# Self-attention scores computed in pairs on the two halves of the TensorE rows, with a narrower spread-key tile and a reordered step plan

A Trainium2 kernel in raw Bass, reviewed for correctness before it was run.

## The reference

~~~python
import numpy as np
import jax
import jax.numpy as jnp
def _softmax(x, axis=-1):
    return jax.nn.softmax(x, axis=axis)
def _gelu(x):
    return jax.nn.gelu(x, approximate=True)
def _silu(x):
    return jax.nn.silu(x)
def _sigmoid(x):
    return jax.nn.sigmoid(x)
def _layernorm(x, axis=-1, eps=1e-05):
    m = jnp.mean(x, axis=axis, keepdims=True)
    v = jnp.var(x, axis=axis, keepdims=True)
    return (x - m) / jnp.sqrt(v + eps)
def _scatter_add(tgt, idx, src, axis=0):
    return tgt.at[idx].add(src)
def _segment_sum(src, seg, n):
    return jax.ops.segment_sum(src, seg, n)
kernel_name = 'mk_decoder_postln_d1_seqx_r4_defcd9'
def setup_inputs(seed: int=0):
    np.random.seed(seed)
    _w = jnp.asarray
    def _rec_inputs():
        import jax
        import jax.numpy as jnp
        _rk = jax.random.key(seed)
        x = -0.0002928 + 1 * jax.random.normal(jax.random.fold_in(_rk, 1), (16, 100, 256), jnp.float32)
        _lenS = 100 - jax.random.randint(jax.random.fold_in(_rk, 7), (16,), 0, max(1, 100 // 4) + 1, jnp.int32)
        _lenS2 = 361 - jax.random.randint(jax.random.fold_in(_rk, 8), (16,), 0, max(1, 361 // 4) + 1, jnp.int32)
        _ctx_1024P = jax.random.normal(jax.random.fold_in(_rk, 11), (16, 16, 256), jnp.float32)
        _ctx_1024c = jax.random.dirichlet(jax.random.fold_in(_rk, 511), 0.3 * jnp.ones((16,), jnp.float32), (16, 361))
        _ctx_1024t = jnp.einsum('bsk,bkd->bsd', _ctx_1024c, _ctx_1024P)
        _ctx_1024t = _ctx_1024t * jax.lax.rsqrt(jnp.mean(jnp.square(_ctx_1024t)) + 1e-12) * 0.953939
        ctx_1024 = -1.39393e-06 + 0.999914 * (_ctx_1024t + 0.3 * jax.random.normal(jax.random.fold_in(_rk, 611), (16, 361, 256), jnp.float32))
        return (x, ctx_1024, _lenS2)
    x, ctx_1024, _lenS2 = _rec_inputs()
    def _L0_attn_setup():
        import jax, jax.numpy as jnp
        import numpy as np
        D_MODEL = 256
        N_HEADS = 16
        HEAD_DIM = D_MODEL // N_HEADS
        SCALE = HEAD_DIM ** (-0.5)
        def apply_rotary(x):
            seq_len = x.shape[-2]
            freqs = 10000.0 ** (jnp.arange(0, HEAD_DIM, 2.0, dtype=jnp.float32) / HEAD_DIM)
            t = jnp.arange(seq_len, dtype=jnp.float32)
            angles = t[:, None] * freqs[None, :]
            sin = jnp.sin(angles)[None, None]
            cos = jnp.cos(angles)[None, None]
            x1, x2 = (x[..., ::2], x[..., 1::2])
            return jnp.concatenate([x1 * cos - x2 * sin, x2 * cos + x1 * sin], axis=-1)
        key = jax.random.key(seed)
        ks = jax.random.split(key, 5)
        B, T = (2, 512)
        std = D_MODEL ** (-0.5)
        return {'x': jax.random.normal(ks[0], (B, T, D_MODEL), dtype=jnp.float32), 'qkv_w': jax.random.normal(ks[1], (D_MODEL, 3 * D_MODEL), dtype=jnp.float32) * std, 'qkv_b': jnp.zeros((3 * D_MODEL,), dtype=jnp.float32), 'out_w': jax.random.normal(ks[2], (D_MODEL, D_MODEL), dtype=jnp.float32) * std, 'out_b': jnp.zeros((D_MODEL,), dtype=jnp.float32)}
    _L0_attn_all = _L0_attn_setup()
    _L0_attn_in = {k: v for k, v in _L0_attn_all.items() if k in ('qkv_w', 'qkv_b', 'out_w', 'out_b')}
    del _L0_attn_all
    def _L0_xattn_setup():
        import jax, jax.numpy as jnp
        import numpy as np
        import math
        B, S, DM, H, DK, DV = (2, 512, 256, 16, 64, 64)
        NEG = -1000000.0
        key = jax.random.key(seed)
        ks = jax.random.split(key, 12)
        inp = {'queries': jax.random.normal(ks[0], (B, S, DM), jnp.float32), 'keys': jax.random.normal(ks[1], (B, S, DM), jnp.float32), 'values': jax.random.normal(ks[2], (B, S, DM), jnp.float32), 'WQ': jax.random.normal(ks[3], (H, DM, DK), jnp.float32) / math.sqrt(DM), 'bQ': jax.random.normal(ks[4], (H, DK), jnp.float32) * 0.02, 'WK': jax.random.normal(ks[5], (H, DM, DK), jnp.float32) / math.sqrt(DM), 'bK': jax.random.normal(ks[6], (H, DK), jnp.float32) * 0.02, 'WV': jax.random.normal(ks[7], (H, DM, DV), jnp.float32) / math.sqrt(DM), 'bV': jax.random.normal(ks[8], (H, DV), jnp.float32) * 0.02, 'WO': jax.random.normal(ks[9], (H * DV, DM), jnp.float32) / math.sqrt(H * DV), 'bO': jax.random.normal(ks[10], (DM,), jnp.float32) * 0.02, 'source_seq_len': jax.random.randint(ks[11], (B,), 1, S + 1).astype(jnp.int64)}
        return inp
    _L0_xattn_all = _L0_xattn_setup()
    _L0_xattn_in = {k: v for k, v in _L0_xattn_all.items() if k in ('WQ', 'bQ', 'WK', 'bK', 'WV', 'bV', 'WO', 'bO')}
    del _L0_xattn_all
    def _L0_ffn_setup():
        import jax, jax.numpy as jnp
        import numpy as np
        B, S, D, E, F = (2, 512, 256, 14, 512)
        key = jax.random.key(seed)
        k = jax.random.split(key, 4)
        h = jax.random.normal(k[0], (B, S, D), dtype=jnp.float32)
        router_w = jax.random.normal(k[1], (D, E), dtype=jnp.float32) * 0.02
        w1 = jax.random.uniform(k[2], (E, D, F), dtype=jnp.float32, minval=-1.0, maxval=1.0) * float(np.sqrt(6.0 / D))
        w2 = jax.random.uniform(k[3], (E, F, D), dtype=jnp.float32, minval=-1.0, maxval=1.0) * float(np.sqrt(6.0 / F))
        b1 = jnp.zeros((E, F), dtype=jnp.float32)
        b2 = jnp.zeros((E, D), dtype=jnp.float32)
        return {'h': h, 'router_w': router_w, 'w1': w1, 'b1': b1, 'w2': w2, 'b2': b2}
    _L0_ffn_all = _L0_ffn_setup()
    _L0_ffn_in = {k: v for k, v in _L0_ffn_all.items() if k in ('router_w', 'w1', 'b1', 'w2', 'b2')}
    del _L0_ffn_all
    return {'x': x, 'ctx_1024': ctx_1024, '_lenS2': _lenS2, 'L0_attn_qkv_w': _L0_attn_in['qkv_w'], 'L0_attn_qkv_b': _L0_attn_in['qkv_b'], 'L0_attn_out_w': _L0_attn_in['out_w'], 'L0_attn_out_b': _L0_attn_in['out_b'], 'L0_xattn_WQ': _L0_xattn_in['WQ'], 'L0_xattn_bQ': _L0_xattn_in['bQ'], 'L0_xattn_WK': _L0_xattn_in['WK'], 'L0_xattn_bK': _L0_xattn_in['bK'], 'L0_xattn_WV': _L0_xattn_in['WV'], 'L0_xattn_bV': _L0_xattn_in['bV'], 'L0_xattn_WO': _L0_xattn_in['WO'], 'L0_xattn_bO': _L0_xattn_in['bO'], 'L0_ffn_router_w': _L0_ffn_in['router_w'], 'L0_ffn_w1': _L0_ffn_in['w1'], 'L0_ffn_b1': _L0_ffn_in['b1'], 'L0_ffn_w2': _L0_ffn_in['w2'], 'L0_ffn_b2': _L0_ffn_in['b2']}
def reference(x, ctx_1024, _lenS2, L0_attn_qkv_w, L0_attn_qkv_b, L0_attn_out_w, L0_attn_out_b, L0_xattn_WQ, L0_xattn_bQ, L0_xattn_WK, L0_xattn_bK, L0_xattn_WV, L0_xattn_bV, L0_xattn_WO, L0_xattn_bO, L0_ffn_router_w, L0_ffn_w1, L0_ffn_b1, L0_ffn_w2, L0_ffn_b2):
    import jax
    import jax.numpy as jnp
    def _L0_attn_ref(x, qkv_w, qkv_b, out_w, out_b):
        import jax, jax.numpy as jnp
        import numpy as np
        D_MODEL = 256
        N_HEADS = 16
        HEAD_DIM = D_MODEL // N_HEADS
        SCALE = HEAD_DIM ** (-0.5)
        def apply_rotary(x):
            seq_len = x.shape[-2]
            freqs = 10000.0 ** (jnp.arange(0, HEAD_DIM, 2.0, dtype=jnp.float32) / HEAD_DIM)
            t = jnp.arange(seq_len, dtype=jnp.float32)
            angles = t[:, None] * freqs[None, :]
            sin = jnp.sin(angles)[None, None]
            cos = jnp.cos(angles)[None, None]
            x1, x2 = (x[..., ::2], x[..., 1::2])
            return jnp.concatenate([x1 * cos - x2 * sin, x2 * cos + x1 * sin], axis=-1)
        B, T, D = x.shape
        qkv = x @ qkv_w + qkv_b
        q, k, v = jnp.split(qkv, 3, axis=-1)
        def to_heads(a):
            return a.reshape(B, T, N_HEADS, HEAD_DIM).transpose(0, 2, 1, 3)
        q, k, v = (to_heads(q), to_heads(k), to_heads(v))
        q = apply_rotary(q)
        k = apply_rotary(k)
        scores = jnp.einsum('bhqd,bhkd->bhqk', q, k) * SCALE
        weights = jax.nn.softmax(scores, axis=-1)
        attn = jnp.einsum('bhqk,bhkd->bhqd', weights, v)
        attn = attn.transpose(0, 2, 1, 3).reshape(B, T, D)
        return attn @ out_w + out_b
    def _L0_xattn_ref(queries, keys, values, WQ, bQ, WK, bK, WV, bV, WO, bO, source_seq_len):
        import jax, jax.numpy as jnp
        import numpy as np
        import math
        B, S, DM, H, DK, DV = (2, 512, 256, 16, 64, 64)
        NEG = -1000000.0
        Bq, Sq, _ = queries.shape
        Sk = keys.shape[1]
        Q = jnp.einsum('bsd,hdk->bhsk', queries, WQ) + bQ[None, :, None, :]
        K = jnp.einsum('btd,hdk->bhtk', keys, WK) + bK[None, :, None, :]
        V = jnp.einsum('btd,hdv->bhtv', values, WV) + bV[None, :, None, :]
        scores = jnp.einsum('bhsk,bhtk->bhst', Q, K) / math.sqrt(Q.shape[-1])
        causal_ok = jnp.arange(Sk)[None, :] <= jnp.arange(Sq)[:, None]
        pad_ok = jnp.arange(Sk)[None, :] < source_seq_len[:, None]
        allowed = causal_ok[None, None, :, :] & pad_ok[:, None, None, :]
        attn = jax.nn.softmax(jnp.where(allowed, scores, NEG), axis=-1)
        heads = jnp.einsum('bhst,bhtv->bhsv', attn, V)
        concat = heads.transpose(0, 2, 1, 3).reshape(Bq, Sq, -1)
        return concat @ WO + bO
    def _L0_ffn_ref(h, router_w, w1, b1, w2, b2):
        import jax, jax.numpy as jnp
        import numpy as np
        B, S, D, E, F = (2, 512, 256, 14, 512)
        Bb, Ss, Dd = h.shape
        x = h.reshape(-1, Dd)
        logits = x @ router_w
        assignments = jnp.argmax(logits, axis=-1)
        probs = jax.nn.softmax(logits, axis=-1)
        weights = jnp.take_along_axis(probs, assignments[:, None], axis=1)[:, 0]
        hid = jnp.einsum('nd,edf->nef', x, w1) + b1
        hid = jax.nn.gelu(hid, approximate=False)
        all_out = jnp.einsum('nef,efd->ned', hid, w2) + b2
        sel = jnp.take_along_axis(all_out, assignments[:, None, None], axis=1)[:, 0, :]
        moe_out = (sel * weights[:, None]).reshape(Bb, Ss, Dd)
        return moe_out
    x = _layernorm(x + _L0_attn_ref(x, L0_attn_qkv_w, L0_attn_qkv_b, L0_attn_out_w, L0_attn_out_b), axis=-1)
    x = _layernorm(x + _L0_xattn_ref(x, ctx_1024, ctx_1024, L0_xattn_WQ, L0_xattn_bQ, L0_xattn_WK, L0_xattn_bK, L0_xattn_WV, L0_xattn_bV, L0_xattn_WO, L0_xattn_bO, _lenS2), axis=-1)
    x = _layernorm(x + _L0_ffn_ref(x, L0_ffn_router_w, L0_ffn_w1, L0_ffn_b1, L0_ffn_w2, L0_ffn_b2), axis=-1)
    return x
_drawn_inputs = setup_inputs
def setup_inputs(seed=0):
    import zlib
    import numpy as np
    out = dict(_drawn_inputs(seed))
    spreads = {'L0_attn_qkv_b': (0.0, 0.1),
     'L0_attn_out_b': (0.0, 0.1),
     'L0_ffn_b1': (0.0, 0.669),
     'L0_ffn_b2': (0.0, 0.668)}
    factors = {'L0_xattn_bQ': 5.932, 'L0_xattn_bK': 8.0}
    for name, (base, spread) in spreads.items():
        noise = np.random.default_rng([zlib.crc32(name.encode()), seed]).standard_normal(out[name].shape)
        drawn = base * np.exp(spread * noise) if base else spread * noise
        out[name] = jnp.asarray(drawn.astype(out[name].dtype))
    for name, factor in factors.items():
        out[name] = (out[name] * factor).astype(out[name].dtype)
    return out
~~~

## The kernel before

This version passed the check below.

Parts that the change does not touch are left out, as marked.

~~~python
from contextlib import ExitStack
import numpy as np
import concourse.bass as bass
from concourse import mybir
F32 = mybir.dt.float32
F32R = mybir.dt.float32r
BF16 = mybir.dt.bfloat16
I32 = mybir.dt.int32
ALU = mybir.AluOpType
ACT = mybir.ActivationFunctionType
AX_X = mybir.AxisListType.X
B, T, D = 16, 100, 256
TK = 361
H = 16
HD = D // H
DK = 64
DC = H * DK
NE, F = 14, 512
P = 128
KC = D // P
GB = 4
NG = B // GB
GT = GB * T
UH = 4
UW = UH * T
UB = H // UH
NU = GB * UB
PAIRS = DC // P
EB = 6
MORE = (B * T - 1) // P
ET = -(-(NE + MORE) // EB)
SLOTS = 3
NEG = -1.0e6
EPS = 1e-5
OUT_OF_RANGE = 4096
class Signal:
# ... lines 37 to 40 left out
    def value(self, turn, name):
        return turn * self.count + self.place[name]
    def at(self, turn, name):
        return self.sem, self.value(turn, name)
    def end(self, turn):
        return self.sem, turn * self.count + self.count
    def mark(self, instruction, name):
        assert name in self.place, name
        instruction.then_inc(self.sem, 1)
class Banked:
    def __init__(self, sem, name, plan, first, bank_of):
        self.of_step = {}
        for own, kinds in (("self", OWN), ("rest", [k for k in PROJECTIONS if k not in OWN])):
            for p in range(2):
                steps = [s for s in plan if s[0] in kinds and bank_of[s] == p]
                steps = [s for s in first if s in steps] + [s for s in steps if s not in first]
                signal = Signal(sem(f"{name}_{own}{p}"), steps)
                for step in steps:
                    self.of_step[step] = signal
    def at(self, turn, step):
        return self.of_step[step].at(turn, step)
    def mark(self, instruction, step):
        self.of_step[step].mark(instruction, step)
    def ends(self, it, first):
        out = []
        for signal in dict.fromkeys(self.of_step.values()):
            ahead = [s for s in first if s in signal.place]
            out.append(signal.at(it + 1, ahead[-1]) if ahead else signal.end(it))
        return out
FIRST = [("xT", 0), ("qk", 0), ("rotary", 0), ("v", 0), ("qkT", 0), ("xT", 1)]
COPIED_BY_VECTOR = {9, 10, 12, 15, 16, 17, 18, 19, 20, 21, 28}
PLAN = [
    ('scores', 0), ('qk', 1), ('sums', 0),
    ('scores', 1),
    ('scores', 2), ('v', 1), ('turn', 0), ('rotary', 1), ('xT', 2), ('qkT', 1), ('sums', 1),
    ('scores', 3), ('cT', 0), ('sums', 2), ('sums', 3), ('pv', 0), ('qk', 2), ('turn', 1),
    ('scores', 4), ('rotary', 2), ('pv', 1), ('sums', 4), ('pv_out', 0), ('cT', 1), ('turn', 2),
    ('scores', 5), ('pv', 2), ('sums', 5), ('turn', 3),
    ('scores', 6), ('cT', 2), ('qkT', 2), ('pv_out', 1), ('pv', 3), ('turn', 4), ('sums', 6), ('v', 2),
    ('scores', 7), ('sums', 7), ('xT', 3), ('pv', 4), ('turn', 5),
    ('scores', 8), ('out', 0), ('qk', 3), ('sums', 8), ('cT', 3), ('pv', 5), ('turn', 6),
    ('scores', 9), ('K', 0), ('pv', 6), ('rotary', 3), ('turn', 7),
    ('scores', 10), ('sums', 9), ('qkT', 3), ('norm1', 0), ('turn', 8), ('pv_out', 2), ('sums', 10), ('pv_out', 3),
    ('K', 1),
    ('scores', 11), ('pv', 7), ('v', 3), ('turn', 9),
    ('scores', 12), ('out', 1), ('sums', 11), ('pv', 8), ('pv', 9), ('yT', 0), ('K', 2), ('norm1', 1), ('turn', 10),
    ('scores', 13), ('sums', 12), ('pv', 10), ('turn', 11), ('sums', 13), ('pv_out', 4), ('yT', 1), ('K', 3),
    ('scores', 14), ('pv', 11), ('turn', 12), ('pv_out', 5), ('K', 4), ('sums', 14),
    ('scores', 15), ('pv', 12), ('turn', 13), ('sums', 15), ('out', 2), ('V', 0, 0), ('turn', 14), ('norm1', 2),
    ('pv', 13), ('pv_out', 6), ('V', 0, 1), ('yT', 2), ('turn', 15), ('pv', 14), ('pv_out', 7), ('K', 5), ('pv', 15),
    ('V', 1, 0), ('out', 3), ('K', 6), ('norm1', 3), ('V', 1, 1), ('yT', 3), ('K', 7), ('Q', 0), ('Q', 1), ('Q', 2),
    ('Q', 3),
    ('scores', 16), ('Q', 4), ('Q', 5),
    ('scores', 17), ('Q', 6), ('sums', 16), ('Q', 7), ('sums', 17),
    ('scores', 18), ('turn', 16),
    ('scores', 19), ('sums', 18), ('turn', 17),
    ('scores', 20), ('pv', 16), ('sums', 19), ('turn', 18), ('pv_out', 8), ('pv', 17),
    ('scores', 21), ('turn', 19), ('sums', 20),
    ('scores', 22), ('sums', 21), ('pv', 18), ('V', 2, 0), ('pv_out', 9), ('sums', 22), ('pv', 19), ('turn', 20),
    ('scores', 23), ('turn', 21), ('sums', 23),
    ('scores', 24), ('wo', 0), ('sums', 24), ('pv', 20), ('norm2', 0), ('pv_out', 10), ('turn', 22),
    ('scores', 25), ('pv', 21), ('V', 2, 1), ('turn', 23),
    ('scores', 26), ('pv', 22), ('rT', 0), ('sums', 25), ('turn', 24), ('pv', 23), ('sums', 26),
    ('scores', 27), ('pv_out', 11), ('V', 3, 0), ('V', 3, 1),
    ('scores', 28), ('turn', 25), ('sums', 27), ('wo', 1), ('turn', 26), ('pv', 24), ('logits', 0), ('pv_out', 12),
    ('sums', 28), ('pv', 25),
    ('scores', 29), ('turn', 27),
    ('scores', 30), ('norm2', 1), ('pv', 26), ('sums', 29), ('pv', 27), ('turn', 28), ('pv_out', 13), ('sums', 30),
    ('scores', 31), ('pv', 28), ('sums', 31), ('turn', 29), ('rT', 1), ('wo', 2), ('turn', 30), ('pv_out', 14),
    ('xT', 0), ('pv', 29), ('turn', 31), ('norm2', 2), ('pv', 30), ('qk', 0), ('pv_out', 15), ('pv', 31),
    ('logits', 1), ('rotary', 0), ('rT', 2), ('wo', 3), ('v', 0), ('norm2', 3), ('logits', 2), ('qkT', 0), ('rT', 3),
    ('xT', 1), ('logits', 3),
]
def attention_plan(splits=()):
    steps = []
    for step in PLAN:
        steps.append(step)
        if step[0] == "sums" and step[1] + 1 in splits:
            steps.append(("split", EARLY_PIECES + splits.index(step[1] + 1)))
    return steps
PROJECTIONS = ("xT", "qk", "v", "qkT", "cT", "K", "out", "yT", "V", "Q", "wo", "rT", "logits")
OWN = ("xT", "qk", "v", "qkT")
EARLY_PIECES = 3
SPLIT_STEPS = (3, 4, 6, 7, 8, 11, 12, 13)
PIECES = {"qk": 2, "v": 2, "out": 3, "K": 5, "V": 7, "Q": 9, "wo": 11}
SPLIT = ("xT", "cT", "yT")
def post_ln_decoder(nc, x, ctx, lens, qkv_w, qkv_b, out_w, out_b, WQ, bQ, WK, bK, WV, bV, WO, bO,
                    router_w, w1, b1, w2, b2, out):
    freqs = np.power(np.float32(10000.0), np.arange(0, HD, 2, dtype=np.float32) / np.float32(HD)).astype(np.float32)
    angles = (np.arange(T, dtype=np.float32)[:, None] * freqs[None, :]).astype(np.float32)
    cos, sin = np.cos(angles).astype(np.float32), np.sin(angles).astype(np.float32)
    rotary_table = np.concatenate([cos, cos, -sin, sin], axis=1)
    later = (np.arange(T)[None, :] > np.arange(T)[:, None]).astype(np.float32)
    own_head = HD ** -0.5 * (np.arange(P)[:, None] // HD == np.arange(P // HD)[None, :]).astype(np.float32)
    def const(name, a):
        return nc.inline_tensor(np.ascontiguousarray(a, np.float32), name=name).ap()
    c_ident = const("c_ident", np.eye(P))
    c_rotary = const("c_rotary", rotary_table)
    c_later = const("c_later", later)
    c_iota = const("c_iota", np.tile(np.arange(P), (P, 1)))
    c_own = const("c_own", own_head)
    c_before = const("c_before", np.triu(np.ones((T, T)), 1))
    c_experts_before = const("c_experts_before", np.tile(np.triu(np.ones((NE, NE)), 1).T.reshape(1, -1), (P, 1)))
    c_token = const("c_token", np.tile(np.arange(T)[:, None], (1, 1)))
    c_batch = const("c_batch", np.tile(np.arange(B)[None, :], (T, 1)))
    c_filled = const("c_filled", np.tile(P * (1 + np.arange(MORE))[None, :], (P, 1)))
    ctx_mean = nc.dram_tensor("ctx_mean", [B, T, D], F32, kind="Internal").ap()
    rows = nc.dram_tensor("token_rows", [B * T, D], F32, kind="Internal").ap()
    plan, first = attention_plan(), FIRST
    first_turn_plan = attention_plan(splits=SPLIT_STEPS)
    last_turn_plan = [step for step in plan if step not in first]
    bank_of = {s: k % 2 for k, s in enumerate([s for s in plan if s[0] in PROJECTIONS])}
    bank_order = [[s for s in bank_of if bank_of[s] == p] for p in range(2)]
    top = ExitStack()
    with top:
        def sem(name):
            return top.enter_context(nc.semaphore(name))
        def psum(name, dt=F32):
            return top.enter_context(nc.psum_tensor(name, [P, 512], dt))
        def sb(name, shape, dt=F32, stack=top):
            return stack.enter_context(nc.sbuf_tensor(name, shape, dt))
        bank = [psum(f"bank{k}") for k in range(8)]
        ident = sb("ident", [P, P])
        iota = sb("iota", [P, P])
        half_power = sb("half_power", [P, 1])
        logits_all = sb("logits_all", [T, B, NE])
        att = ExitStack()
        with att:
            def ab(name, shape, dt=F32):
                return sb(name, shape, dt, att)
            Wqkv = [ab(f"Wqkv_{p}", [P, KC, 3 * D], F32R) for p in "hl"]
            Wout = [ab(f"Wout_{p}", [P, KC, D], F32R) for p in "hl"]
            WQs = [ab(f"WQ_{p}", [P, KC, DC], F32R) for p in "hl"]
            WKs = [ab(f"WK_{p}", [P, KC, DC], F32R) for p in "hl"]
            WVs = [ab(f"WV_{p}", [P, KC, DC], F32R) for p in "hl"]
            WOs = [ab(f"WO_{p}", [P, PAIRS, D], F32R) for p in "hl"]
            Wr = ab("Wr", [P, KC, NE])
            qkv_bias = ab("qkv_bias", [T, 3 * D])
            out_bias = ab("out_bias", [T, D])
            v_bias = ab("v_bias", [T, DC])
            o_bias = ab("o_bias", [T, D])
            q_bias = ab("q_bias", [P, PAIRS])
            q_bias_scaled = ab("q_bias_scaled", [P, PAIRS])
            k_bias = ab("k_bias", [P, PAIRS])
            rotary = ab("rotary", [T, 4 * (HD // 2)])
            later_sb = ab("later_sb", [T, T])
            own = ab("own", [P, P // HD])
            ident_neg = ab("ident_neg", [T, T], BF16)
            len_i = ab("len_i", [T, B], I32)
            len_f = ab("len_f", [T, B])
            mask_b = ab("mask_b", [T, GB, T], BF16)
            xs = ab("xs", [T, GB, D])
            cy = ab("cy", [T, GB, D])
            xT = [ab(f"xT_{p}", [P, KC, T], F32R) for p in "hl"]
            cT = [ab(f"cT_{p}", [P, KC, GT], F32R) for p in "hl"]
            yT = [ab(f"yT_{p}", [P, KC, GT], F32R) for p in "hl"]
            qk = ab("qk", [T, 2 * D])
            rot = ab("rot", [T, 2 * D])
            rot_b = ab("rot_b", [T, 2 * D])
            rT = ab("rT", [P, KC, T])
            qkT = ab("qkT", [P, 2, 2 * KC, T])
            kD = ab("kD", [P, 2, KC, P // HD, T])
            vS = ab("vS", [T, 2, H, 2 * HD])
            probs = ab("probs", [T, SLOTS, UW])
            probsT = ab("probsT", [T, 2, UW])
            neg_max = ab("neg_max", [T, SLOTS, UH])
            row_sum = ab("row_sum", [T, SLOTS, UH])
            row_inv = ab("row_inv", [T, SLOTS, UH])
            oS = [ab(f"oS_{p}", [P, KC, T], F32R) for p in "hl"]
            oX = [ab(f"oX_{p}", [P, PAIRS, T], F32R) for p in "hl"]
            qX = ab("qX", [P, PAIRS, GT])
            kX = ab("kX", [P, GB, PAIRS, 2, T])
            vX = ab("vX", [T, 2, DC])
            y1 = ab("y1", [T, GB, D])
            added = ab("added", [T, D])
            stats = ab("stats", [T, 6])
            waiter = ab("waiter", [1, 1])
            fixed_mark = ab("fixed_mark", [1, 1])
            mean_var = ab("mean_var", [T, 2])
            var_eps = ab("var_eps", [T, 1])
            rstd = ab("rstd", [T, 1])
            keys_flat = kX[:, :, :, :, :].rearrange("p j m h t -> p (j m h t)")
            fix_a, fix_b = keys_flat[:, 0:D], keys_flat[:, D:2 * D]
            len_row = ab("len_row", [1, B], I32)
            sc_bank, pt_bank, pv_bank, pj_bank = bank[0:2], bank[2:4], bank[4:6], bank[6:8]
            def spread_keys(j, c):
                keys = qkT[:, j % 2, KC + c, :].unsqueeze(1).broadcast_to([P, P // HD, T])
                return kD[:, j % 2, c, :, :], keys, own[:, :].unsqueeze(2).broadcast_to([P, P // HD, T])
            small_in = sem("small_in")
            late_in = sem("late_in")
            lens_in = sem("lens_in")
            raw_in = [sem(f"raw_in{k}") for k in range(3)]
            weights_hi = sem("weights_hi")
            weights_lo = sem("weights_lo")
            set_up = sem("set_up")
            late_set = sem("late_set")
            ctx_fixed = sem("ctx_fixed")
            fix_dma = [sem(f"fix_dma{b}") for b in range(B)]
            fix_step = [sem(f"fix_step{b}") for b in range(B)]
            x_in = sem("x_in")
            c_in = sem("c_in")
            y_stored = sem("y_stored")
            units = list(range(2 * NU))
            jobs = list(range(NU))
            scores_ready = Signal(sem("scores_ready"), units)
            max_ready = Signal(sem("max_ready"), units)
            exp_ready = Signal(sem("exp_ready"), units)
            inv_ready = Signal(sem("inv_ready"), units)
            probs_ready = Signal(sem("probs_ready"), units)
            turned = Signal(sem("turned"), units)
            probsT_ready = Signal(sem("probsT_ready"), units)
            pv_done = Signal(sem("pv_done"), units)
            o_high = Signal(sem("o_high"), jobs)
            o_low = Signal(sem("o_low"), jobs)
            pj_ready = Banked(sem, "ready", plan, first, bank_of)
            pj_taken = Banked(sem, "taken", plan, first, bank_of)
            part_high = {k: Signal(sem(f"{k}_high"), [(k, j) for j in range(GB)]) for k in SPLIT}
            rot_steps = Signal(sem("rot_steps"), [(j, k) for j in range(GB) for k in range(2)])
            keys_ready = [Signal(sem(f"keys_ready{c}"), list(range(GB))) for c in range(KC)]
            x_biased = Signal(sem("x_biased"), list(range(GB)))
            y1_biased = Signal(sem("y1_biased"), list(range(GB)))
            ln_names = [s for s in plan if s[0] in ("out", "wo")]
            ln_stats = Signal(sem("ln_stats"), ln_names)
            ln_mean = Signal(sem("ln_mean"), ln_names)
# ... lines 265 to 268 left out
            BEFORE_LOOP, LAST = -1, NG - 1
            def first_turn(it):
                return isinstance(it, int) and it <= 0
            first_of_kind = [("qk", 0), ("v", 0), ("out", 0), ("K", 0), ("V", 0, 0), ("Q", 0), ("wo", 0)]
            def before_loop(it):
                return isinstance(it, int) and it == BEFORE_LOOP
            def last_turn(it):
                return isinstance(it, int) and it == LAST
            def turn_of(step, it):
                return it + 1 if step in first else it
            block = att.enter_context(nc.Block())
            def pieces():
                out = []
                def add(parts, cut, source):
                    out.append((cut(parts[0]), cut(parts[1]), source))
                for c in range(KC):
                    add(Wqkv, lambda t: t[:, c, :], [qkv_w[c * P:(c + 1) * P, :]])
# ... lines 286 to 289 left out
                for c in range(2):
                    m = slice(c * PAIRS // 2, (c + 1) * PAIRS // 2)
                    add(WOs, lambda t: t[:, m, :].rearrange("p c w -> p (c w)"), [WO.rearrange("(m p) n -> p m n", p=P)[:, m, :]])
                return out
            weight_pieces = pieces()
            slots = qX[:, :, :].rearrange("p m t -> p (m t)")[:, 0:3 * DC].rearrange("p (s w) -> p s w", s=3)
            def raw(k):
                return slots[:, k % 3, 0:weight_pieces[k][0].shape[1]]
            def raw_there(k):
                return raw_in[k % 3], 16 * (k // 3 + 1)
            N_SMALL = 5 * 16
            N_LATE = 7 * 16
            @block.sync
            def _(sp):
                def load_piece(k):
# ... lines 305 to 310 left out
                    sp.dma_start(target, source).then_inc(raw_in[k % 3], 16)
                bc = lambda ap, n, w: ap.rearrange("(o n) -> o n", o=1).broadcast_to([n, w])
                sp.dma_start(len_row[:, :], lens.rearrange("(o n) -> o n", o=1)).then_inc(lens_in, 16)
                sp.dma_start(len_i[:, :], bc(lens, T, B)).then_inc(lens_in, 16)
# ... lines 315 to 318 left out
                for dst, src in (
                    (rotary[:, :], c_rotary), (own[:, :], c_own),
                    (qkv_bias[:, :], bc(qkv_b, T, 3 * D)), (out_bias[:, :], bc(out_b, T, D)),
                ):
                    sp.dma_start(dst, src).then_inc(small_in, 16)
                load_piece(EARLY_PIECES - 1)
                for dst, src in (
                    (later_sb[:, :], c_later), (iota[:, :], c_iota),
                    (v_bias[:, :], bV.rearrange("(o h) k -> o (h k)", o=1).broadcast_to([T, DC])),
                    (o_bias[:, :], bc(bO, T, D)),
                    (k_bias[:, :], bK.rearrange("(m two) k -> (two k) m", two=2)),
# ... lines 330 to 358 left out
            def _(pool):
# ... lines 360 to 386 left out
                def do(step, it):
                    g = turn_of(step, it)
                    kind, n = step[0], step[1]
                    if first_turn(it) and step == ("cT", 0):
                        pool.wait_ge(late_in, N_LATE)
                    if kind == "rotary":
# ... lines 393 to 408 left out
                    elif kind == "yT":
                            pool.wait_ge(*pj_ready.at(g, ("yT", n)))
                            y1_biased.mark(pool.tensor_tensor(y1[:, n, :], y1[:, n, :], o_bias[:, :], ALU.add), n)
                def turn(steps, it):
                    for step in steps:
                        do(step, it)
# ... lines 415 to 421 left out
            def _(act):
# ... lines 423 to 429 left out
                def do(step, it):
# ... lines 431 to 496 left out
                    elif kind == "rT":
                        act.wait_ge(*pj_ready.at(g, step))
                        pj_taken.mark(act.copy(rT[:, :, :], ps[:, 0:KC * T].rearrange("p (c t) -> p c t", c=KC)), step)
                def turn(steps, it):
                    for step in steps:
                        do(step, it)
# ... lines 503 to 511 left out
            def _(dve):
# ... lines 513 to 532 left out
                def do(step, it):
# ... lines 534 to 560 left out
                    elif kind == "rotary":
# ... lines 562 to 569 left out
                        if n:
                            dve.wait_ge(*pj_ready.at(g, ("qkT", n - 1)))
                        for s in range(2):
                            dve.tensor_tensor(out4[:, :, s, :], pairs[:, :, s, :], table(0), ALU.mult)
# ... lines 574 to 591 left out
                    elif kind == "scores":
                        s = n % SLOTS
                        src = sc_bank[n % 2][0:T, 0:UW].rearrange("p (h k) -> p h k", h=UH)
                        dve.wait_ge(*scores_ready.at(g, n))
                        max_ready.mark(dve.tensor_reduce(neg_max[:, s, :], src, AX_X, ALU.max, negate=True), n)
                    elif kind == "sums":
                        s = n % SLOTS
                        dve.wait_ge(*exp_ready.at(g, n))
                        inv_ready.mark(dve.reciprocal(row_inv[:, s, :], row_sum[:, s, :]), n)
                    elif kind == "turn" and n in COPIED_BY_VECTOR:
                        dve.wait_ge(*turned.at(g, n))
                        if n >= 2:
                            dve.wait_ge(*pv_done.at(g, n - 2))
                        probsT_ready.mark(dve.tensor_copy(probsT[:, n % 2, :], pt_bank[n % 2][0:T, 0:UW]), n)
                    elif kind == "pv_out":
                        dve.wait_ge(*o_high.at(g, n))
                        if n < NU // 2:
                            i = dve.tensor_tensor(oS[1][:, n % 2, :], pv_bank[n % 2][:, 0:T], oS[0][:, n % 2, :].bitcast(F32), ALU.subtract)
                        else:
                            m4 = ((n - NU // 2) % 2) * 4
                            i = dve.tensor_tensor(oX[1][:, m4:m4 + 4, :], pv_bank[n % 2][:, 0:4 * T].rearrange("p (c t) -> p c t", c=4),
                                                  oX[0][:, m4:m4 + 4, :].bitcast(F32), ALU.subtract)
                        o_low.mark(i, n)
                    elif kind == "V":
                        half = step[2]
                        dve.wait_ge(*pj_ready.at(g, step))
                        if n >= 2:
                            dve.wait_ge(*pv_done.at(g, NU + UB * (n - 1) - 1))
                        w = slice(half * 512, (half + 1) * 512)
                        pj_taken.mark(dve.tensor_tensor(vX[:, n % 2, w], ps[0:T, :], v_bias[:, w], ALU.add), step)
                    elif kind == "out":
# ... lines 623 to 633 left out
                    elif kind == "logits":
                        dve.wait_ge(*pj_ready.at(g, step))
                        i = dve.tensor_copy(logits_all[:, bass.ds(g * GB + n, 1), :].rearrange("p o e -> p (o e)"), ps[0:T, 0:NE])
                        pj_taken.mark(i, step)
                def turn(steps, it):
                    for step in steps:
                        do(step, it)
                    for last in pj_ready.ends(it, () if last_turn(it) else first):
                        dve.wait_ge(*last)
                    dve.wait_ge(*probs_ready.end(it))
# ... lines 644 to 646 left out
                with dve.Fori(1, NG - 1) as it:
                    turn(plan, it)
                turn(last_turn_plan, LAST)
            @block.tensor
            def _(pe):
                pe.wait_ge(small_in, N_SMALL)
                pe.wait_ge(set_up, 2)
                def taken(turn, steps, but=None):
                    last = {}
                    for step in sorted(steps, key=lambda s: pj_taken.of_step[s].place[s]):
                        last[pj_taken.of_step[step]] = step
                    for signal, step in last.items():
                        if signal is not but:
                            pe.wait_ge(*signal.at(turn, step))
                def three(ps, lefts, rights):
                    pairs = [(0, 0), (0, 1), (1, 0)]
                    n = len(lefts[0])
                    for k in range(n):
                        for q, (a, b) in enumerate(pairs):
                            i = pe.matmul(ps, lefts[a][k], rights[b][k], start=(k == 0 and q == 0),
                                          stop=(k == n - 1 and q == 2))
                    return i
                def do(step, it):
                    g = turn_of(step, it)
                    kind, n = step[0], step[1]
                    if first_turn(it) and step == ("scores", NU):
                        pe.wait_ge(late_in, N_LATE)
                        pe.wait_ge(late_set, 4)
                    if first_turn(it) and step in first_of_kind:
                        pe.wait_ge(weights_lo, PIECES[kind])
                    if kind in PROJECTIONS:
                        p = bank_of[step]
                        ps = pj_bank[p]
                        bank_before = [s for s in bank_order[p][:bank_order[p].index(step)] if (s in first or not before_loop(it)) and not (s in first and last_turn(it))]
                        own_signal = None
                        if bank_before:
                            own_signal = pj_taken.of_step[bank_before[-1]]
# ... lines 684 to 688 left out
                    if kind in ("xT", "cT", "yT", "rT"):
# ... lines 690 to 695 left out
                        elif kind == "yT":
                            pe.wait_ge(*ln_done.at(g, ("out", n)))
                            src = y1[:, n, :]
                        else:
                            pe.wait_ge(*ln_done.at(g, ("wo", n)))
                            src = cy[:, n, :]
# ... lines 702 to 704 left out
                    elif kind in ("qk", "v"):
                        lo, hi = (0, 2 * D) if kind == "qk" else (2 * D, 3 * D)
                        i = three(ps[0:T, 0:hi - lo], [[t[:, c, :] for c in range(KC)] for t in xT],
                                  [[t[:, c, lo:hi] for c in range(KC)] for t in Wqkv])
                        pj_ready.mark(i, step)
                    elif kind == "qkT":
                        pe.wait_ge(*rot_steps.at(g, (n, 1)))
                        for c in range(2 * KC):
                            i = pe.transpose(ps[:, c * T:(c + 1) * T], rot[:, c * P:(c + 1) * P], ident[0:T, 0:T])
                        pj_ready.mark(i, step)
                    elif kind in ("K", "Q"):
                        if kind == "K":
                            W, rhs = WKs, cT
                        else:
                            W, rhs = WQs, yT
                        i = three(ps[:, 0:GT], [[t[:, c, n * P:(n + 1) * P] for c in range(KC)] for t in W],
                                  [[t[:, c, :] for c in range(KC)] for t in rhs])
                        pj_ready.mark(i, step)
                    elif kind == "V":
                        w = slice(step[2] * 512, (step[2] + 1) * 512)
                        i = three(ps[0:T, :], [[t[:, c, n * T:(n + 1) * T] for c in range(KC)] for t in cT],
                                  [[t[:, c, w] for c in range(KC)] for t in WVs])
                        pj_ready.mark(i, step)
                    elif kind == "out":
                        pe.wait_ge(*o_low.at(g, 2 * n + 1))
                        i = three(ps[0:T, 0:D], [[t[:, c, :] for c in range(KC)] for t in oS],
                                  [[t[:, c, :] for c in range(KC)] for t in Wout])
                        pj_ready.mark(i, step)
                    elif kind == "wo":
                        pe.wait_ge(*o_low.at(g, NU // 2 + 2 * n + 1))
                        i = three(ps[0:T, 0:D], [[t[:, m, :] for m in range(PAIRS)] for t in oX],
                                  [[t[:, m, :] for m in range(PAIRS)] for t in WOs])
                        pj_ready.mark(i, step)
                    elif kind == "logits":
                        for c in range(KC):
                            i = pe.matmul(ps[0:T, 0:NE], rT[:, c, :], Wr[:, c, :], start=(c == 0), stop=(c == KC - 1))
                        pj_ready.mark(i, step)
                    elif kind == "scores":
                        ps = sc_bank[n % 2]
                        if n >= 2:
                            pe.wait_ge(*exp_ready.at(g, n - 2))
                        if n < NU:
                            j, c = n // UB, n % UB
                            if c % 2 == 0:
                                pe.wait_ge(*keys_ready[c // 2].at(g, j))
                            i = pe.matmul(ps[0:T, 0:UW], qkT[:, j % 2, c // 2, :],
                                          kD[:, j % 2, c // 2, (c % 2) * UH:(c % 2 + 1) * UH, :].rearrange("p h t -> p (h t)"),
                                          start=True, stop=True)
                        else:
                            j, c = (n - NU) // UB, n % UB
                            if j == 0:
                                taken(g, [("Q", 2 * c), ("Q", 2 * c + 1), ("K", 2 * c), ("K", 2 * c + 1)])
                            pe.wait_ge(*mask_ready.at(g, j))
                            pe.matmul(ps[0:T, 0:UW].rearrange("p (h t) -> p h t", h=UH), ident_neg[:, :],
                                      mask_b[:, j, :].unsqueeze(1).broadcast_to([T, UH, T]), start=True, stop=False, skip_group_check=True)
                            for q in range(2):
                                m = 2 * c + q
                                i = pe.matmul(ps[0:T, q * 2 * T:(q + 1) * 2 * T], qX[:, m, j * T:(j + 1) * T],
                                              kX[:, j, m, :, :].rearrange("p h t -> p (h t)"), start=False, stop=(q == 1), skip_group_check=True)
                        scores_ready.mark(i, n)
                    elif kind == "turn":
                        pe.wait_ge(*probs_ready.at(g, n))
                        if n >= 2:
                            pe.wait_ge(*probsT_ready.at(g, n - 2))
                        for h in range(UH):
                            i = pe.transpose(pt_bank[n % 2][0:T, h * T:(h + 1) * T], probs[:, n % SLOTS, h * T:(h + 1) * T], ident[0:T, 0:T])
                        turned.mark(i, n)
                    elif kind == "pv":
                        job = n // 2
                        ps = pv_bank[job % 2]
                        pe.wait_ge(*probsT_ready.at(g, n))
                        if job >= 2 and n % 2 == 0:
                            pe.wait_ge(*o_low.at(g, job - 2))
                        for h in range(UH):
                            pt = probsT[:, n % 2, h * T:(h + 1) * T]
                            if n < NU:
                                j = n // UB
                                head = (n % UB) * UH + h
                                if h == 0:
                                    taken(g, [("v", j)])
                                r = 32 * ((head // 2) % 4)
                                i = pe.matmul(ps[r:r + 32, 0:T], vS[:, j % 2, head, :], pt, start=(head % 2 == 0), stop=(head % 2 == 1), skip_group_check=True)
                            else:
                                j = (n - NU) // UB
                                head = (n % UB) * UH + h
                                if h == 0:
                                    taken(g, [("V", j, head * DK // 512)])
# ... lines 792 to 794 left out
                        pv_done.mark(i, n)
                def turn(steps, it):
                    for step in steps:
                        do(step, it)
                    for last in pj_taken.ends(it, () if last_turn(it) else first):
                        pe.wait_ge(*last)
                for step in first:
                    do(step, BEFORE_LOOP)
                turn(first_turn_plan, 0)
                with pe.Fori(1, NG - 1) as it:
                    turn(plan, it)
                turn(last_turn_plan, LAST)
        experts_block(nc, top, sem, sb, bank, ident, iota, half_power, logits_all, rows,
                      c_before, c_experts_before, c_token, c_batch, c_filled, w1, b1, w2, b2, out)
def experts_block(nc, top, sem, sb, bank, ident, iota, half_power, logits_all, rows,
                  c_before, c_experts_before, c_token, c_batch, c_filled, w1, b1, w2, b2, out):
    NX = EB * (ET + 1)
    FT = F // P
    EARLY_WEIGHTS = 3
    EARLY = 2
# ... lines 815 to 921 left out
    RANKS = slice(0, B * NE)
    block = top.enter_context(nc.Block())
    @block.sync
    def _(sp):
# ... lines 926 to 934 left out
        for k in range(EARLY_WEIGHTS):
            load_first(k)
        sp.dma_start(b2r[:, :, :], b2.rearrange("(o e) d -> o e d", o=1).broadcast_to([P, NE, D])).then_inc(b2_in, 16)
        sp.wait_ge(rows_asked, 1)
        for k in range(EARLY_WEIGHTS, EB):
# ... lines 940 to 1036 left out
    def _(pool):
# ... lines 1038 to 1057 left out
        with pool.Fori(0, ET) as g:
            used = pool.value_load(turn_used[0:1, bass.ds(g, 1)])
            with pool.If(used > 0):
                for k in range(EB):
# ... lines 1062 to 1069 left out
                    pool.indirect_dma_start(out=out.rearrange("b t d -> (b t) d"), out_offset=bass.IndirectOffsetOnAxis(ap=store_x[k][:, :], axis=0),
                                            in_=res[k][:, :], in_offset=None, bounds_check=B * T - 1, oob_is_err=False).then_inc(out_stored[k], 16)
                    pool.wait_ge(*y_summed.at(g, k))
                    gather(k, g * EB + (EB + k), load_x_ready.sem, load_x_ready.value(g, k))
    @block.vector
    def _(dve):
# ... lines 1076 to 1118 left out
        link(dve.tensor_tensor(blk_f[:, :], away[:, :], expert_own[:, :], ALU.add))
        dve.tensor_tensor(at_blk[:, :, 0, :], iota[0:T, 0:NX].unsqueeze(1).broadcast_to([T, B, NX]), wide(blk_f[:, :], T, NX), ALU.is_equal).then_inc(blocks_marked, 1)
        dve.tensor_tensor(at_row[:, :, :], iota[0:T, :].unsqueeze(1).broadcast_to([T, B, P]), wide(row_f[:, :], T, P), ALU.is_equal)
        dve.wait_ge(blocks_marked, 1)
# ... lines 1123 to 1130 left out
        dve.tensor_copy(expert_i[:, 0:NE], iota[:, 0:NE])
        dve.tensor_scalar(expert_i[:, NE:NX], expert_f[:, :], float(NE - 1), None, ALU.min).then_inc(expert_ready, 1)
        dve.tensor_scalar(turn_used[:, :], iota[:, 0:ET], float(EB), n_used[:, :], ALU.mult, ALU.is_lt).then_inc(expert_ready, 1)
        dve.wait_ge(inverted, 1)
# ... lines 1135 to 1168 left out
_INS = ["x", "ctx_1024", "_lenS2", "L0_attn_qkv_w", "L0_attn_qkv_b", "L0_attn_out_w", "L0_attn_out_b",
        "L0_xattn_WQ", "L0_xattn_bQ", "L0_xattn_WK", "L0_xattn_bK", "L0_xattn_WV", "L0_xattn_bV",
        "L0_xattn_WO", "L0_xattn_bO", "L0_ffn_router_w", "L0_ffn_w1", "L0_ffn_b1", "L0_ffn_w2", "L0_ffn_b2"]
_OUTS = [((B, T, D), "float32")]
def kernel(**inputs):
# ... lines 1174 to 1179 left out
    for name in _INS:
        a = _np.ascontiguousarray(inputs[name])
        arrays[f"in_{name}_dram"] = a
        args.append(nc.dram_tensor(f"in_{name}_dram", a.shape, _mybir.dt.from_np(a.dtype), kind="ExternalInput").ap())
    for i, (shape, dtype) in enumerate(_OUTS):
        dt = _mybir.dt.from_np(_np.dtype(dtype))
        args.append(nc.dram_tensor(f"out_{i}_dram", shape, dt, kind="ExternalOutput").ap())
# ... lines 1187 to 1191 left out
~~~

## The change

The self-attention scores of a unit used to contract over all 128 rows, although only the 64 rows of its four heads carry nonzero keys. The new version contracts each unit over its own 64 rows, so even units use rows 0–63 and odd units rows 64–127. `paired` puts the two matmuls next to each other so they can overlap in different row groups, each with its own PSUM bank. `kD` and `own` shrink from eight head columns to four, which also halves the work of spreading the keys.

~~~diff
--- before.py
+++ after.py
@@ -110,11 +110,20 @@
     ('xT', 0), ('pv', 29), ('turn', 31), ('norm2', 2), ('pv', 30), ('qk', 0), ('pv_out', 15), ('pv', 31),
     ('logits', 1), ('rotary', 0), ('rT', 2), ('wo', 3), ('v', 0), ('norm2', 3), ('logits', 2), ('qkT', 0), ('rT', 3),
     ('xT', 1), ('logits', 3),
 ]
+def paired(plan):
+    steps = []
+    for step in plan:
+        if step[0] == "scores" and step[1] < NU:
+            if step[1] % 2 == 0:
+                steps += [step, ("scores", step[1] + 1)]
+        else:
+            steps.append(step)
+    return steps
 def attention_plan(splits=()):
     steps = []
-    for step in PLAN:
+    for step in paired(PLAN):
         steps.append(step)
         if step[0] == "sums" and step[1] + 1 in splits:
             steps.append(("split", EARLY_PIECES + splits.index(step[1] + 1)))
     return steps
@@ -130,9 +139,9 @@
     angles = (np.arange(T, dtype=np.float32)[:, None] * freqs[None, :]).astype(np.float32)
     cos, sin = np.cos(angles).astype(np.float32), np.sin(angles).astype(np.float32)
     rotary_table = np.concatenate([cos, cos, -sin, sin], axis=1)
     later = (np.arange(T)[None, :] > np.arange(T)[:, None]).astype(np.float32)
-    own_head = HD ** -0.5 * (np.arange(P)[:, None] // HD == np.arange(P // HD)[None, :]).astype(np.float32)
+    own_head = HD ** -0.5 * (np.arange(P)[:, None] % (P // 2) // HD == np.arange(UH)[None, :]).astype(np.float32)
     def const(name, a):
         return nc.inline_tensor(np.ascontiguousarray(a, np.float32), name=name).ap()
     c_ident = const("c_ident", np.eye(P))
     c_rotary = const("c_rotary", rotary_table)
@@ -183,9 +192,9 @@
             q_bias_scaled = ab("q_bias_scaled", [P, PAIRS])
             k_bias = ab("k_bias", [P, PAIRS])
             rotary = ab("rotary", [T, 4 * (HD // 2)])
             later_sb = ab("later_sb", [T, T])
-            own = ab("own", [P, P // HD])
+            own = ab("own", [P, UH])
             ident_neg = ab("ident_neg", [T, T], BF16)
             len_i = ab("len_i", [T, B], I32)
             len_f = ab("len_f", [T, B])
             mask_b = ab("mask_b", [T, GB, T], BF16)
@@ -198,9 +207,9 @@
             rot = ab("rot", [T, 2 * D])
             rot_b = ab("rot_b", [T, 2 * D])
             rT = ab("rT", [P, KC, T])
             qkT = ab("qkT", [P, 2, 2 * KC, T])
-            kD = ab("kD", [P, 2, KC, P // HD, T])
+            kD = ab("kD", [P, 2, KC, UH, T])
             vS = ab("vS", [T, 2, H, 2 * HD])
             probs = ab("probs", [T, SLOTS, UW])
             probsT = ab("probsT", [T, 2, UW])
             neg_max = ab("neg_max", [T, SLOTS, UH])
@@ -223,10 +232,10 @@
             fix_a, fix_b = keys_flat[:, 0:D], keys_flat[:, D:2 * D]
             len_row = ab("len_row", [1, B], I32)
             sc_bank, pt_bank, pv_bank, pj_bank = bank[0:2], bank[2:4], bank[4:6], bank[6:8]
             def spread_keys(j, c):
-                keys = qkT[:, j % 2, KC + c, :].unsqueeze(1).broadcast_to([P, P // HD, T])
-                return kD[:, j % 2, c, :, :], keys, own[:, :].unsqueeze(2).broadcast_to([P, P // HD, T])
+                keys = qkT[:, j % 2, KC + c, :].unsqueeze(1).broadcast_to([P, UH, T])
+                return kD[:, j % 2, c, :, :], keys, own[:, :].unsqueeze(2).broadcast_to([P, UH, T])
             small_in = sem("small_in")
             late_in = sem("late_in")
             lens_in = sem("lens_in")
             raw_in = [sem(f"raw_in{k}") for k in range(3)]
@@ -746,10 +755,11 @@
                         if n < NU:
                             j, c = n // UB, n % UB
                             if c % 2 == 0:
                                 pe.wait_ge(*keys_ready[c // 2].at(g, j))
-                            i = pe.matmul(ps[0:T, 0:UW], qkT[:, j % 2, c // 2, :],
-                                          kD[:, j % 2, c // 2, (c % 2) * UH:(c % 2 + 1) * UH, :].rearrange("p h t -> p (h t)"),
+                            rows_of = slice((c % 2) * (P // 2), (c % 2 + 1) * (P // 2))
+                            i = pe.matmul(ps[0:T, 0:UW], qkT[rows_of, j % 2, c // 2, :],
+                                          kD[rows_of, j % 2, c // 2, :, :].rearrange("p h t -> p (h t)"),
                                           start=True, stop=True)
                         else:
                             j, c = (n - NU) // UB, n % UB
                             if j == 0:
~~~

## The check

The check is the build for the chip, then a run in the instruction-level simulator with its race detector on. The run must end, and the outputs must be finite and agree with the reference within bounds. The ways it can end:

A. it passes
B. a data race: two accesses to the same memory (SBUF, PSUM or DRAM) that nothing orders, a PSUM bank conflict among them
C. a semaphore race: a wait that different increments can meet, or an increment or clear that is not ordered with a wait and can change what the wait sees
D. deadlock or hang: instructions wait on each other for ever, whether the build finds the cycle, the simulator stops, or the run times out
E. NaN or inf turns up in an output or on the way
F. wrong values: finite, but they differ from the reference by more than the check allows
G. a read of memory that was never written or still holds another tile's data, or an access out of bounds
H. the build refuses the kernel: no space, an operand or instruction that the hardware rules do not allow, or a check of the builder such as low-precision accumulation
I. the chip stops the program with an error

## The review, before the run

**Values.** `own_head` is now `(p % 64) // 16 == h`, times the scale. Rows 0–63 hold heads 0–3 of a chunk and rows 64–127 hold heads 4–7. Unit `c` reads `rows_of` = 64·(c%2) onward from chunk `c // 2`, so it gets heads 4c..4c+3 as before. The dropped rows contributed only zeros. `c_own`, `own`, `kD` and both `broadcast_to` calls in `spread_keys` agree on `[P, UH, T]`, and every part of `kD` that is read is written.

**Operand rules.** Both operands start at partition 0 or 64 with 64 rows. The output starts at partition 0 and is 400 fp32 wide, which fits one bank. The Trainium skill's TensorE page allows row tiles at 0/32/64/96 that match the operands' start. SBUF use falls by 6400 bytes per partition for `kD`.

**PSUM banks.** Units 2k and 2k+1 may overlap, but they write `sc_bank[0]` and `sc_bank[1]`. Reuse of a bank is still held by `pe.wait_ge(*exp_ready.at(g, n - 2))`. Matmuls complete in program order, so `scores_ready` still counts in order.

**Semaphore places.** `paired` keeps scores ascending 0..31. All other steps keep their relative order, so `bank_of`, the projection signals and the split positions are unchanged.

**Slot reuse.** `probs` has three slots. Formerly turn n−3 preceded scores n for every self-attention unit. Now scores 3, 5, 7, 9, 11, 13 and 15 precede turns 0, 2, 4, 6, 8, 10 and 12. ScalarE's exp must therefore have its own wait on `turned`, and that code is not shown. The old plan already had `('scores', 28), ('turn', 25)`, with both units in slot 1. It passed the race detector, so program order alone was not protecting the slot. `neg_max` is protected by the `exp_ready` wait on PE. `row_sum` and `row_inv` follow from the same `turned` chain.

**Deadlock.** ScalarE now stalls at each odd score until PE reaches turn n−3. PE must get there without any ScalarE step placed after that score.
- After scores 3: `v 1`, then turn 0. The bank predecessor is from the previous turn, and `sums 0` is earlier.
- After scores 5: pv 1, cT 1, turn 2. cT 1 needs cT 0 taken, and turn 1 and sums 2 are earlier.
- After scores 7: cT 2 needs qk 2 taken, qkT 2 needs cT 1 taken, and pv 3 needs turn 3. All are earlier.
- After scores 9: out 0, qk 3, cT 3, pv 5, turn 6. cT 3 shares bank 1 with out 0, so it needs out 0 taken. That is expected to be VectorE's residual add, and VectorE is not stalled: scores 9 needs only exp 7.
- After scores 11: qkT 3 needs rotary 3 and cT 3, then turn 8 needs sums 8. All are earlier.
- After scores 13: out 1, pv 8, pv 9, yT 0, K 2, turn 10. K 2 needs out 1 taken, again by VectorE. yT 0 needs norm1 0, and turn 10 needs sums 10 and turn 8's copy. All of those are earlier.
- After scores 15: pv 11, then turn 12. sums 12 and turn 11 are earlier.

The next pair's waits also close. Scores 2k+3 waits for exp 2k+1, which needs turn 2k−2, and that turn precedes scores 2k+2 in the plan. The first-turn split after `sums 11` falls inside the scores 13 window, but nothing PE needs before turn 10 lies behind it.

**Keys.** `keys_ready[c // 2]` is waited at even `c` and covers the odd unit that follows at once. Overwrites of `qkT` and `kD` two batches later come after scores that have only moved earlier.

**Turn boundary.** Scores 0 and 1 have no explicit bank wait. The previous turn's pv 31 on PE already implies exp 30 and 31.

**Least trust.** The ScalarE stall at odd scores deserves the least trust, especially the 9 and 13 windows, because the engine bodies there are hidden. Next is fp32 row tiling at partition 64, which no visible code used before.

Chances: A 80, B 5, C 2, D 6, E 1, F 2, G 1, H 3, I 0.

Forecast: A

## The result

The version passed the check. It also gave the right result on a Trainium2 chip.

## An earlier try

An earlier version of this change deadlocked:

~~~text
DeadlockException: Deadlock detected!
simulate(): machine quiescent with 34 timeline(s) still parked — deadlock:
  core 0 I-1100: parked on DeviceAcquire { device: Engine { engine: Activation, component: WAIT_STAGE }, role: OTHER, parts: DeviceParts { mask: 65535, mode: 0 } }
  core 0 I-1100: parked on SemWait { wait: SyncWait { sync_type: semaphore, id: 147, ant_name: Some("max_ready"), wait_mode: sem_ge_imm, wait_value: Some(1), wait_reg: None }, receive_overhead_ns: 8 }
  core 0 I-1101: parked on DeviceAcquire { device: Engine { engine: Activation, component: WAIT_STAGE }, role: OTHER, parts: DeviceParts { mask: 65535, mode: 0 } }
  core 0 I-1102: parked on DeviceAcquire { device: Engine { engine: Activation, component: WAIT_STAGE }, role: OTHER, parts: DeviceParts { mask: 65535, mode: 0 } }
  core 0 I-1103: parked on DeviceAcquire { device: Engine { engine: Activation, component: WAIT_STAGE }, role: OTHER, parts: DeviceParts { mask: 65535, mode: 0 } }
  core 0 I-1105: parked on DeviceAcquire { device: Engine { engine: Activation, component: WAIT_STAGE }, role: OTHER, parts: DeviceParts { mask: 65535, mode: 0 } }
[cut]
~~~

From that version to this one:

~~~diff
--- before.py
+++ after.py
@@ -109,20 +109,20 @@
     ('scores', 31), ('pv', 28), ('sums', 31), ('turn', 29), ('rT', 1), ('wo', 2), ('turn', 30), ('pv_out', 14),
     ('xT', 0), ('pv', 29), ('turn', 31), ('norm2', 2), ('pv', 30), ('qk', 0), ('pv_out', 15), ('pv', 31),
     ('logits', 1), ('rotary', 0), ('rT', 2), ('wo', 3), ('v', 0), ('norm2', 3), ('logits', 2), ('qkT', 0), ('rT', 3),
     ('xT', 1), ('logits', 3),
 ]
 def paired(plan):
     steps = []
     for step in plan:
         if step[0] == "scores" and step[1] < NU:
-            if step[1] % 2:
-                steps += [("scores", step[1] - 1), step]
+            if step[1] % 2 == 0:
+                steps += [step, ("scores", step[1] + 1)]
         else:
             steps.append(step)
     return steps
 def attention_plan(splits=()):
     steps = []
     for step in paired(PLAN):
         steps.append(step)
         if step[0] == "sums" and step[1] + 1 in splits:
             steps.append(("split", EARLY_PIECES + splits.index(step[1] + 1)))
~~~

## Which parts matter

Each of these was run through the same check:

- the change without its part at lines 114 to 116 (from `def attention_plan(splits=()):`) of the kernel before: passed the check
- the change without its part at lines 134 to 134 (from `own_head = HD ** -0.5 * (np.arange(P)[:, None] // HD == np.arange(P //`) of the kernel before: was refused by the build ("AssertionError: in_.size() = 1024, out.size() = 512 in_.shape = (128, 8), out.shape = (128, 4) /   line 1197, in kernel: post_ln_decoder(nc, *args) /   line 311, in post_ln_decoder: @block.sync")
- the change without its part at lines 187 to 187 (from `own = ab("own", [P, P // HD])`) of the kernel before: was refused by the build ("AssertionError: in_.size() = 512, out.size() = 1024 in_.shape = (128, 4), out.shape = (128, 8) /   line 1197, in kernel: post_ln_decoder(nc, *args) /   line 311, in post_ln_decoder: @block.sync")

## Why

**Step order on VectorE: the earlier try decides this.** VectorE runs its steps in plan order. At `sums` n it executes `dve.wait_ge(*exp_ready.at(g, n))`. At `scores` n it raises `max_ready`, which ScalarE waits for. `PLAN` opens `('scores', 0), ('qk', 1), ('sums', 0),` and then `('scores', 1),`.

The earlier `paired` moved each even score down to its odd partner, so the order became `qk 1`, `sums 0`, `scores 0`, `scores 1`. In code order the waiter, VectorE at `sums 0`, came before the holder, VectorE's own `max_ready.mark(...)` at `scores 0`. `sums 0` waits for exp 0, exp 0 waits for that maximum, and VectorE cannot reach it.

The printed message agrees: ScalarE is parked on `max_ready` with `wait_value: Some(1)`. The list is cut, so VectorE's own park is not visible. The step from exp 0 to `exp_ready` is inferred.

The present line `steps += [step, ("scores", step[1] + 1)]` moves the odd score up instead. Scores then only move earlier, and each still precedes its own `sums` and `turn`.

**The opposite risk: a score too early.** `probs` has three slots, and scores 3 now precedes turn 0. ScalarE must hold exp 3 until turn 0 has read the slot. The old plan already had `('scores', 28), ('turn', 25)`, both in slot 1, and passed the race detector; the new order passed too.

The pair 2k+2, 2k+3 waits on PE for exp 2k and exp 2k+1 through `pe.wait_ge(*exp_ready.at(g, n - 2))`. Exp 2k+1 in turn needs turn 2k−2. Counted in the plan, turns 0, 2, 4, 6, 8, 10 and 12 each stand between the pair that stalls on them and the next pair, so these waits by themselves form no cycle; the other steps PE meets on the way to each turn were traced in the review.

**The two halves.** Even units read rows 0–63 and odd units rows 64–127, by `rows_of`. The `% (P // 2)` in `own_head` puts heads 0–3 of a chunk in the lower half and heads 4–7 in the upper half, both over columns 0–3. Without it, rows 64–127 would be all zero and odd units would get zero scores: finite wrong values (not run).

Shapes must change together. Keeping the old `own_head`, or the old `own`, was refused by the build with mismatched sizes (1024 against 512, and the reverse).

**Banks.** The pair writes `sc_bank[n % 2]`, so its two matmuls go to different banks. The Trainium skill's PSUM page says that two TensorE writes from different row tiles of one tiling mode into one bank and quadrant collide when they overlap. A single shared bank would have exposed the pair to that (not run).

**Keys.** `keys_ready[c // 2]` is waited at even `c` only. Both units of a pair use the same chunk, so the odd unit that follows directly is covered.

**What the runs do not settle.** The version without the `paired` part passed, so adjacency is not needed for right values. No run shows that the two matmuls overlap or that time is saved. The `kD` and matmul parts were not removed separately. The ScalarE body is left out, so its wait for `turned` is inferred.

## On a chip

The version also gave the right result on a Trainium2 chip. A simulator pass by itself does not show how two row tiles behave on a chip when they really overlap; the skill's PSUM page says a collision of such writes in one bank and quadrant raises an error at four or more fp32 columns per matmul, and gives silently wrong sums at one or two. The pair here writes 400 columns each, and the code keeps the two apart with `sc_bank[n % 2]`. Nothing shown measures the overlap or its gain.

## The review in hindsight

The forecast was right. The step that decided it was the window-by-window trace, which checked that turn n−3 can be reached on PE while ScalarE stalls at each odd score. It was joined by the observation that `('scores', 28), ('turn', 25)` had already put a score ahead of the turn that frees its slot. That turned a suspected race on `probs` into a question of progress, which the plan text could answer.

One gap is real. The review says that `paired` "keeps scores ascending" and that other steps keep their relative order. It never states that each score must stay ahead of its own `sums` on VectorE. That is the order the earlier try broke. The remark that scores "have only moved earlier" implies it, but appears only under keys. A plain comparison of `('scores', n)` against `('sums', n)` in the paired list would have closed it directly.

The review's doubt about row tiling at partition 64 was fair, and both the check and the chip run settled it for this kernel.

## What to carry to other kernels

When steps in a plan shared by several engines are moved, check for each moved step that it still precedes every step on the same engine that depends on its result, directly or through another engine; an in-order engine that waits before its own producing step deadlocks. Moving a producer earlier keeps that order, but then check that it still follows what it waits for, count slots, confirm that the step that frees a slot stands before the next wait that depends on it, and check that nothing on the way to that step waits for the stalled engine. When matmuls are split over row tiles that may overlap, give each its own PSUM bank.
